# Lengthening the expert pipeline by one step: second- and third-layer lags and the routing-weight hand-off

A Trainium2 kernel in raw Bass, reviewed for correctness before it was run.

## The reference

~~~python
import numpy as np
import jax
import jax.numpy as jnp
def _softmax(x, axis=-1):
    return jax.nn.softmax(x, axis=axis)
def _gelu(x):
    return jax.nn.gelu(x, approximate=True)
def _silu(x):
    return jax.nn.silu(x)
def _sigmoid(x):
    return jax.nn.sigmoid(x)
def _layernorm(x, axis=-1, eps=1e-05):
    m = jnp.mean(x, axis=axis, keepdims=True)
    v = jnp.var(x, axis=axis, keepdims=True)
    return (x - m) / jnp.sqrt(v + eps)
def _scatter_add(tgt, idx, src, axis=0):
    return tgt.at[idx].add(src)
def _segment_sum(src, seg, n):
    return jax.ops.segment_sum(src, seg, n)
kernel_name = 'mk_adj_ffn_d1_adj_r2_4b586a'
def setup_inputs(seed: int=0):
    np.random.seed(seed)
    _w = jnp.asarray
    def _rec_inputs():
        import jax
        import jax.numpy as jnp
        _gk = jax.random.key(seed)
        x = -0.001547 + 1.001 * jax.random.normal(jax.random.fold_in(_gk, 1), (64, 128, 128), jnp.float32)
        _a = jax.random.bernoulli(jax.random.fold_in(_gk, 2), 0.015625, (64, 128, 128))
        _a = jnp.logical_or(_a, jnp.swapaxes(_a, -1, -2))
        _a = jnp.logical_or(_a, jnp.eye(128, dtype=bool))
        adj = _a.astype(jnp.int32)
        _nm = jnp.ones((64, 128), dtype=bool)
        nodemask = jnp.where(_nm, 1.0, 0.0).astype(jnp.float32)
        return (x, adj, nodemask)
    x, adj, nodemask = _rec_inputs()
    def _L0_gnn_setup():
        import jax, jax.numpy as jnp
        import numpy as np
        D_MODEL = 128
        NUM_REL = 40
        def _direction(x, W, Wg, b, bg, adj, rel_ids):
            h = x @ W.T
            g = h @ Wg.T
            vals = (h[:, :, None, :] + b) * jax.nn.sigmoid(g[:, :, None, :] + bg)
            onehot = (adj[..., None] == rel_ids).astype(h.dtype)
            return jnp.einsum('bnmr,bmrd->bnd', onehot, vals)
        key = jax.random.key(seed)
        ks = jax.random.split(key, 16)
        B, N, d = (2, 256, D_MODEL)
        s = 0.02
        inp = {'node': jax.random.normal(ks[0], (B, N, d), dtype=jnp.float32), 'node_mask': jnp.ones((B, N), dtype=jnp.float32), 'adj_mat': jax.random.randint(ks[1], (B, N, N), 0, 41, dtype=jnp.int32), 'W_fwd': jax.random.normal(ks[2], (d, d), dtype=jnp.float32) * s, 'W_bwd': jax.random.normal(ks[3], (d, d), dtype=jnp.float32) * s, 'W_loop': jax.random.normal(ks[4], (d, d), dtype=jnp.float32) * s, 'Wg_fwd': jax.random.normal(ks[5], (d, d), dtype=jnp.float32) * s, 'Wg_bwd': jax.random.normal(ks[6], (d, d), dtype=jnp.float32) * s, 'Wg_loop': jax.random.normal(ks[7], (d, d), dtype=jnp.float32) * s, 'b_fwd': jax.random.normal(ks[8], (NUM_REL - 1, d), dtype=jnp.float32) * s, 'b_bwd': jax.random.normal(ks[9], (NUM_REL - 1, d), dtype=jnp.float32) * s, 'b_loop': jax.random.normal(ks[10], (1, d), dtype=jnp.float32) * s, 'bg_fwd': jax.random.normal(ks[11], (NUM_REL - 1, d), dtype=jnp.float32) * s, 'bg_bwd': jax.random.normal(ks[12], (NUM_REL - 1, d), dtype=jnp.float32) * s, 'bg_loop': jax.random.normal(ks[13], (1, d), dtype=jnp.float32) * s}
        return inp
    _L0_gnn_all = _L0_gnn_setup()
    _L0_gnn_in = {k: v for k, v in _L0_gnn_all.items() if k in ('W_fwd', 'W_bwd', 'W_loop', 'Wg_fwd', 'Wg_bwd', 'Wg_loop', 'b_fwd', 'b_bwd', 'b_loop', 'bg_fwd', 'bg_bwd', 'bg_loop')}
    del _L0_gnn_all
    def _L0_ffn_setup():
        import jax, jax.numpy as jnp
        import numpy as np
        E, D, H, TOP_K = (6, 128, 128, 2)
        ROUTER_H = D // 2
        key = jax.random.key(seed)
        ks = jax.random.split(key, 12)
        s = 1.0 / np.sqrt(D)
        sh = 1.0 / np.sqrt(H)
        sr = 1.0 / np.sqrt(ROUTER_H)
        return {'features': jax.random.normal(ks[0], (8, 2048, D), dtype=jnp.float32), 'router_w1': jax.random.uniform(ks[1], (D, ROUTER_H), jnp.float32, -s, s), 'router_b1': jnp.zeros((ROUTER_H,), jnp.float32), 'router_w2': jax.random.uniform(ks[2], (ROUTER_H, E), jnp.float32, -sr, sr), 'router_b2': jnp.zeros((E,), jnp.float32), 'expert_w1': jax.random.uniform(ks[3], (E, D, H), jnp.float32, -s, s), 'expert_b1': jnp.zeros((E, H), jnp.float32), 'expert_w2': jax.random.uniform(ks[4], (E, H, H), jnp.float32, -sh, sh), 'expert_b2': jnp.zeros((E, H), jnp.float32), 'expert_w3': jax.random.uniform(ks[5], (E, H, D), jnp.float32, -sh, sh), 'expert_b3': jnp.zeros((E, D), jnp.float32)}
    _L0_ffn_all = _L0_ffn_setup()
    _L0_ffn_in = {k: v for k, v in _L0_ffn_all.items() if k in ('router_w1', 'router_b1', 'router_w2', 'router_b2', 'expert_w1', 'expert_b1', 'expert_w2', 'expert_b2', 'expert_w3', 'expert_b3')}
    del _L0_ffn_all
    return {'x': x, 'adj': adj, 'nodemask': nodemask, 'L0_gnn_W_fwd': _L0_gnn_in['W_fwd'], 'L0_gnn_W_bwd': _L0_gnn_in['W_bwd'], 'L0_gnn_W_loop': _L0_gnn_in['W_loop'], 'L0_gnn_Wg_fwd': _L0_gnn_in['Wg_fwd'], 'L0_gnn_Wg_bwd': _L0_gnn_in['Wg_bwd'], 'L0_gnn_Wg_loop': _L0_gnn_in['Wg_loop'], 'L0_gnn_b_fwd': _L0_gnn_in['b_fwd'], 'L0_gnn_b_bwd': _L0_gnn_in['b_bwd'], 'L0_gnn_b_loop': _L0_gnn_in['b_loop'], 'L0_gnn_bg_fwd': _L0_gnn_in['bg_fwd'], 'L0_gnn_bg_bwd': _L0_gnn_in['bg_bwd'], 'L0_gnn_bg_loop': _L0_gnn_in['bg_loop'], 'L0_ffn_router_w1': _L0_ffn_in['router_w1'], 'L0_ffn_router_b1': _L0_ffn_in['router_b1'], 'L0_ffn_router_w2': _L0_ffn_in['router_w2'], 'L0_ffn_router_b2': _L0_ffn_in['router_b2'], 'L0_ffn_expert_w1': _L0_ffn_in['expert_w1'], 'L0_ffn_expert_b1': _L0_ffn_in['expert_b1'], 'L0_ffn_expert_w2': _L0_ffn_in['expert_w2'], 'L0_ffn_expert_b2': _L0_ffn_in['expert_b2'], 'L0_ffn_expert_w3': _L0_ffn_in['expert_w3'], 'L0_ffn_expert_b3': _L0_ffn_in['expert_b3']}
def reference(x, adj, nodemask, L0_gnn_W_fwd, L0_gnn_W_bwd, L0_gnn_W_loop, L0_gnn_Wg_fwd, L0_gnn_Wg_bwd, L0_gnn_Wg_loop, L0_gnn_b_fwd, L0_gnn_b_bwd, L0_gnn_b_loop, L0_gnn_bg_fwd, L0_gnn_bg_bwd, L0_gnn_bg_loop, L0_ffn_router_w1, L0_ffn_router_b1, L0_ffn_router_w2, L0_ffn_router_b2, L0_ffn_expert_w1, L0_ffn_expert_b1, L0_ffn_expert_w2, L0_ffn_expert_b2, L0_ffn_expert_w3, L0_ffn_expert_b3):
    import jax
    import jax.numpy as jnp
    def _L0_gnn_ref(node, node_mask, adj_mat, W_fwd, W_bwd, W_loop, Wg_fwd, Wg_bwd, Wg_loop, b_fwd, b_bwd, b_loop, bg_fwd, bg_bwd, bg_loop):
        import jax, jax.numpy as jnp
        import numpy as np
        D_MODEL = 128
        NUM_REL = 40
        def _direction(x, W, Wg, b, bg, adj, rel_ids):
            h = x @ W.T
            g = h @ Wg.T
            vals = (h[:, :, None, :] + b) * jax.nn.sigmoid(g[:, :, None, :] + bg)
            onehot = (adj[..., None] == rel_ids).astype(h.dtype)
            return jnp.einsum('bnmr,bmrd->bnd', onehot, vals)
        rels = jnp.arange(2, NUM_REL + 1, dtype=adj_mat.dtype)
        rel1 = jnp.array([1], dtype=adj_mat.dtype)
        adj_t = jnp.swapaxes(adj_mat, -1, -2)
        out = _direction(node, W_fwd, Wg_fwd, b_fwd, bg_fwd, adj_mat, rels)
        out = out + _direction(node, W_bwd, Wg_bwd, b_bwd, bg_bwd, adj_t, rels)
        out = out + _direction(node, W_loop, Wg_loop, b_loop, bg_loop, adj_t, rel1)
        return jax.nn.relu(out)
    def _L0_ffn_ref(features, router_w1, router_b1, router_w2, router_b2, expert_w1, expert_b1, expert_w2, expert_b2, expert_w3, expert_b3):
        import jax, jax.numpy as jnp
        import numpy as np
        E, D, H, TOP_K = (6, 128, 128, 2)
        ROUTER_H = D // 2
        rh = jax.nn.relu(features @ router_w1 + router_b1)
        expert_logits = jax.nn.softmax(rh @ router_w2 + router_b2, axis=-1)
        top_w, top_i = jax.lax.top_k(expert_logits, TOP_K)
        routing_weights = jax.nn.softmax(top_w, axis=-1)
        h1 = jax.nn.relu(jnp.einsum('bsd,edh->bseh', features, expert_w1) + expert_b1)
        h2 = jax.nn.relu(jnp.einsum('bseh,ehf->bsef', h1, expert_w2) + expert_b2)
        expert_out = jnp.einsum('bsef,efo->bseo', h2, expert_w3) + expert_b3
        sel = jnp.take_along_axis(expert_out, top_i[:, :, :, None], axis=2)
        combined = jnp.sum(sel * routing_weights[..., None], axis=2)
        return combined
    x = x + _L0_gnn_ref(_layernorm(x, axis=-1), nodemask, adj, L0_gnn_W_fwd, L0_gnn_W_bwd, L0_gnn_W_loop, L0_gnn_Wg_fwd, L0_gnn_Wg_bwd, L0_gnn_Wg_loop, L0_gnn_b_fwd, L0_gnn_b_bwd, L0_gnn_b_loop, L0_gnn_bg_fwd, L0_gnn_bg_bwd, L0_gnn_bg_loop)
    x = x + _L0_ffn_ref(_layernorm(x, axis=-1), L0_ffn_router_w1, L0_ffn_router_b1, L0_ffn_router_w2, L0_ffn_router_b2, L0_ffn_expert_w1, L0_ffn_expert_b1, L0_ffn_expert_w2, L0_ffn_expert_b2, L0_ffn_expert_w3, L0_ffn_expert_b3)
    return x
_drawn_inputs = setup_inputs
def setup_inputs(seed=0):
    import zlib
    import numpy as np
    out = dict(_drawn_inputs(seed))
    spreads = {'L0_ffn_router_b1': (0.0, 0.1),
     'L0_ffn_router_b2': (0.0, 0.1),
     'L0_ffn_expert_b1': (0.0, 0.729),
     'L0_ffn_expert_b2': (0.0, 0.272),
     'L0_ffn_expert_b3': (0.0, 0.1)}
    factors = {'L0_gnn_Wg_loop': 7.093, 'L0_gnn_bg_loop': 22.013}
    for name, (base, spread) in spreads.items():
        noise = np.random.default_rng([zlib.crc32(name.encode()), seed]).standard_normal(out[name].shape)
        drawn = base * np.exp(spread * noise) if base else spread * noise
        out[name] = jnp.asarray(drawn.astype(out[name].dtype))
    for name, factor in factors.items():
        out[name] = (out[name] * factor).astype(out[name].dtype)
    return out
~~~

## The kernel before

This version passed the check below.

Parts that the change does not touch are left out, as marked.

~~~python
from contextlib import ExitStack
import concourse.bass as bass
from concourse import mybir
F32 = mybir.dt.float32
F32R = mybir.dt.float32r
I32 = mybir.dt.int32
ALU = mybir.AluOpType
ACT = mybir.ActivationFunctionType
AX = mybir.AxisListType
P = 128
GRAPHS = 64
GB = 4
TOK = GB * P
GROUPS = GRAPHS // GB
EXPERTS = 6
STEPS = EXPERTS
ROUTER_H = 64
RELS = 39
REL_CHUNK = 13
L2_LAG = 5
L3_LAG = 7
R1_RING = 6
R2_RING = 3
LN_EPS = 1e-5
BLK = 32
DMA = 16
def wait(eng, sem, value):
    if not (isinstance(value, int) and value <= 0):
        eng.wait_ge(sem, value)
def wait_apart(eng, sem, value, reached):
    if not isinstance(value, int):
        value = eng.snap(eng.to_reg(value))
    eng.wait_ge(reached, 1)
    wait(eng, sem, value)
def live(g):
    return not isinstance(g, int) or 0 <= g < GROUPS
def group_at(i, s, lag):
    return i + (s - lag) // EXPERTS
def pipeline(eng, iteration, run=0, ahead=2):
    last = (GROUPS - ahead) // 2
    for i in range(-2, 2):
        iteration(i, i + GROUPS * run, i % 2)
    with eng.Fori(1, last) as pair:
        for parity in range(2):
            i = pair * 2 + parity
            iteration(i, i + GROUPS * run, parity)
    for i in range(2 * last, GROUPS + 2):
        iteration(i, i + GROUPS * run, i % 2)
def adj_ffn_kernel(nc, x, adj, w_fwd, w_bwd, w_loop, wg_fwd, wg_bwd, wg_loop, b_fwd, b_bwd, b_loop,
                   bg_fwd, bg_bwd, bg_loop, router_w1, router_b1, router_w2, router_b2,
                   expert_w1, expert_b1, expert_w2, expert_b2, expert_w3, expert_b3, out):
    with ExitStack() as ctx:
        ctx.enter_context(nc.allow_non_contiguous_dma(reason="bias columns and rows of tokens"))
        def sb(name, shape, dt=F32):
            return ctx.enter_context(nc.sbuf_tensor(name, shape, dt))
        def sem(name):
            return ctx.enter_context(nc.semaphore(name))
        ident = sb("ident", [P, P])
        raw_w = [sb(f"raw_w{n}", [P, EXPERTS, P]) for n in range(3)]
        w_hi = [sb(f"w_hi{n}", [P, EXPERTS, P], F32R) for n in range(3)]
        w_lo = [sb(f"w_lo{n}", [P, EXPERTS, P], F32R) for n in range(3)]
        bias2 = sb("bias2", [P, EXPERTS])
        raw_b3 = sb("raw_b3", [P, P])
        b3_split = sb("b3_split", [P, P], F32R)
        select = sb("select", [P, EXPERTS, P], F32R)
        raw_b1 = sb("raw_b1", [P, EXPERTS, P])
        raw_router = sb("raw_router", [P, P])
        raw_router_b = sb("raw_router_b", [P, P])
        router_hi = sb("router_hi", [P, P], F32R)
        router_lo = sb("router_lo", [P, P], F32R)
        logit_w = sb("logit_w", [P, EXPERTS])
        logit_bias = sb("logit_bias", [P, EXPERTS])
        priority = sb("priority", [P, GB, EXPERTS])
        minus_half = sb("minus_half", [P, GB])
        raw_loop = sb("raw_loop", [P, 2, P])
        wg_t = sb("wg_t", [P, P])
        hg = sb("hg", [P, 2, P])
        hg_hi = sb("hg_hi", [P, 2, P], F32R)
        hg_lo = sb("hg_lo", [P, 2, P], F32R)
        raw_hg_b = sb("raw_hg_b", [P, 2, P])
        ones = sb("ones", [P, P])
        X = sb("X", [P, GROUPS * TOK])
        adj_in = sb("adj_in", [P, 2, TOK], I32)
        loop_edges = sb("loop_edges", [P, TOK], F32R)
        over_one = sb("over_one", [P, TOK])
        over_sum = sb("over_sum", [P, 2])
        over_all = sb("over_all", [P, 1])
        minus_one = sb("minus_one", [P, 1])
        stats = sb("stats", [P, 2, GB, 6])
        mean_var = sb("mean_var", [P, 2, GB, 2])
        var_eps = sb("var_eps", [P, 2, GB])
        rstd = sb("rstd", [P, 2, GB])
        spread = sb("spread", [P, 2, GB])
        centre = sb("centre", [P, 2, GB])
        xn = sb("xn", [P, 2, TOK])
        xg_hi = sb("xg_hi", [P, TOK], F32R)
        xg_lo = sb("xg_lo", [P, TOK], F32R)
        gate = sb("gate", [P, GB, P])
        vals = sb("vals", [P, GB, P])
        vals_hi = sb("vals_hi", [P, TOK], F32R)
        vals_lo = sb("vals_lo", [P, TOK], F32R)
        xf_hi = sb("xf_hi", [P, 2, TOK], F32R)
        xf_lo = sb("xf_lo", [P, 2, TOK], F32R)
        router_h = sb("router_h", [P, TOK])
        rt = {n: sb("rt_" + n, [P, GB, EXPERTS]) for n in
              ("z", "shifted", "exp", "p", "rest", "hit", "rank", "first", "second", "both", "diff", "tilt", "w")}
        rc = {n: sb("rc_" + n, [P, GB]) for n in
              ("max", "sum", "rsum", "p1", "p2", "best1", "best2", "gap", "tanh")}
        w_parts = sb("w_parts", [P, GB, P])
        w_blocks_f = w_parts[:, :, :].rearrange("p b (q c) -> p b q c", c=BLK)
        w_blocks = w_parts[:, :, :].bitcast(F32R).rearrange("p b (q c) -> p b q c", c=BLK)
# ... lines 112 to 133 left out
        ps_l1 = [ctx.enter_context(nc.psum_tensor(f"ps_l1_{n}", [P, TOK], F32)) for n in range(2)]
        ps_l2 = [ctx.enter_context(nc.psum_tensor(f"ps_l2_{n}", [P, TOK], F32)) for n in range(2)]
        ps_l3 = ctx.enter_context(nc.psum_tensor("ps_l3", [P, TOK], F32))
        ps_w = ctx.enter_context(nc.psum_tensor("ps_w", [P, TOK], F32))
        ps_side = ctx.enter_context(nc.psum_tensor("ps_side", [P, 2 * TOK], F32))
# ... lines 139 to 182 left out
        s_route_act = sem("s_route_act")
        s_w_t = sem("s_w_t")
        s_w_rows = sem("s_w_rows")
        s_l1 = sem("s_l1")
        s_r1_hi = sem("s_r1_hi")
# ... lines 188 to 221 left out
        GEN_STEPS = 5
        ROUTE = 24
# ... lines 224 to 233 left out
        N_PREP_HG = 7
        N_PREP_1, N_PREP = 8, 15
        N_CONST = 3 + EXPERTS + 2
        def loads(g):
            return DMA * (g // 2 + 1)
        def load_inputs(act):
            act.dma_start(raw_loop[:, 0], w_loop).then_inc(s_hg_loaded, DMA)
            act.dma_start(raw_loop[:, 1], wg_loop).then_inc(s_hg_loaded, DMA)
            act.dma_start(raw_hg_b[:, 0], b_loop[0].partition_broadcast(P)).then_inc(s_hg_loaded, DMA)
            act.dma_start(raw_hg_b[:, 1], bg_loop[0].partition_broadcast(P)).then_inc(s_hg_loaded, DMA)
            act.dma_start(raw_w[0][:, :, :], expert_w1.rearrange("e d f -> d e f")).then_inc(s_w1_loaded, DMA)
            act.dma_start(raw_b1[:, :, :], expert_b1.partition_broadcast(P)).then_inc(s_w1_loaded, DMA)
            for half in range(2):
                o = slice(half * ROUTER_H, (half + 1) * ROUTER_H)
                act.dma_start(raw_router[:, o], router_w1).then_inc(s_w1_loaded, DMA)
                act.dma_start(raw_router_b[:, o], router_b1.partition_broadcast(P)).then_inc(s_w1_loaded, DMA)
            for n, w in ((1, expert_w2), (2, expert_w3)):
                act.dma_start(raw_w[n][:, :, :], w.rearrange("e d f -> d e f")).then_inc(s_rest_loaded, DMA)
            act.dma_start(logit_bias[:, :], router_b2.partition_broadcast(P)).then_inc(s_rest_loaded, DMA)
            act.dma_start(bias2[:, :], expert_b2.rearrange("e h -> h e")).then_inc(s_rest_loaded, DMA)
            act.wait_ge(s_zeroed, 2)
            act.dma_start(logit_w[0:ROUTER_H], router_w2).then_inc(s_rest_loaded, DMA)
            for n in range(4):
                act.dma_start(raw_b3[n * BLK:n * BLK + EXPERTS], expert_b3).then_inc(s_rest_loaded, DMA)
        def sp_pipeline(sp, run):
            def load(g, parity):
                wait_apart(sp, s_ln1, g - 1, s_ident)
                wait(sp, s_edges, g - 1)
                wait(sp, s_over, g - 1)
                sp.dma_start(tok3(X_of(g)), x_v[:, bass.ds(g, 1)].rearrange("p g b d -> p (g b) d"))\
                    .then_inc(s_x_loaded[parity], DMA)
                sp.dma_start(tok3(adj_in[:, parity]), adj_v[:, bass.ds(g, 1)].rearrange("p g b d -> p (g b) d"))\
                    .then_inc(s_adj_loaded[parity], DMA)
            def iteration(i, n, parity):
                if run == 0 and live(i + 3):
                    load(i + 3, 1 - parity)
                if live(i - 2):
                    wait_apart(sp, s_final, n - 1, s_ident)
                    sp.dma_start(out_v[:, bass.ds(i - 2, 1)].rearrange("p g b d -> p (g b) d"), tok3(X_of(i - 2)))\
                        .then_inc(s_stored, DMA)
            if run == 0:
                sp.wait_ge(s_ident, 1)
                load(0, 0)
            pipeline(sp, iteration, run, ahead=4)
            sp.wait_ge(s_stored, DMA * GROUPS * (run + 1))
        def pool_constants(pool):
            nc.gpsimd.memset(ident[:, :], 0.0).then_inc(s_ident, 1)
            nc.gpsimd.memset(logit_w[:, :], 0.0).then_inc(s_zeroed, 1)
            nc.gpsimd.memset(raw_b3[:, :], 0.0).then_inc(s_zeroed, 1)
            pool.wait_ge(s_ident, 1)
            nc.gpsimd.affine_select(out=ident[:, :], in_=ident[:, :], compare_op=ALU.not_equal, fill=1.0,
                                    base=0, pattern=[[-1, P]], channel_multiplier=1).then_inc(s_ident, 1)
            nc.gpsimd.memset(minus_half[:, :], -0.5).then_inc(s_const, 1)
            nc.gpsimd.memset(ones[:, :], 1.0).then_inc(s_const, 1)
            nc.gpsimd.memset(w_parts[:, :, :], 0.0).then_inc(s_const, 1)
            for e in range(EXPERTS):
                nc.gpsimd.memset(priority[:, :, e:e + 1], float(EXPERTS - e)).then_inc(s_const, 1)
            nc.gpsimd.memset(minus_one[:, :], -1.0).then_inc(s_const, 1)
            nc.gpsimd.memset(over_all[:, :], 0.0).then_inc(s_const, 1)
            pool.wait_ge(s_const, 1)
        def pool_pipeline(pool, run):
            def rstd_of(norm, c, s_var, s_rstd, s_xn):
                pool.wait_ge(s_var, c + 1)
                wait(pool, s_xn, c)
                nc.gpsimd.tensor_tensor(rstd[:, norm], var_eps[:, norm], minus_half[:, :], ALU.pow)\
                    .then_inc(s_rstd, 1)
                pool.wait_ge(s_rstd, 3 * c + 1)
                nc.gpsimd.tensor_tensor(spread[:, norm], var_eps[:, norm], rstd[:, norm], ALU.mult)\
                    .then_inc(s_rstd, 1)
                pool.wait_ge(s_rstd, 3 * c + 2)
                nc.gpsimd.tensor_tensor(centre[:, norm], mean_var[:, norm, :, 0], spread[:, norm], ALU.subtract)\
                    .then_inc(s_rstd, 1)
            def iteration(i, n, parity):
                for s in range(STEPS):
                    if s == 1 and run == 0 and live(i + 2):
                        rstd_of(0, n + 2, s_ln1, s_rstd1, s_xn1)
                    if s == 1 and run == 0 and live(i + 1):
                        pool.wait_ge(s_vals_hi, n + 2)
                        wait(pool, s_agg, n + 1)
                        nc.gpsimd.tensor_tensor(tok3(vals_lo[:, :]), vals[:, :, :], tok3(vals_hi[:, :]).bitcast(F32),
                                                ALU.subtract).then_inc(s_vals_lo, 1)
                    if s == 4 and live(i + 1):
                        rstd_of(1, n + 1, s_ln2, s_rstd2, s_xn2)
                    if live(group_at(i, s, L2_LAG)):
                        k = EXPERTS * n + s - L2_LAG
                        r = s % R2_RING
                        pool.wait_ge(s_r2_hi, k + 1)
                        wait(pool, s_l3, k + 1 - R2_RING)
                        nc.gpsimd.tensor_tensor(r2_lo[:, r], v2[:, s % 2], r2_hi[:, r].bitcast(F32), ALU.subtract)\
                            .then_inc(s_r2_lo, 1)
            pipeline(pool, iteration, run)
        def act_pipeline(act, run):
            gnn = run == 0
            def iteration(i, n, parity):
                for s in range(STEPS):
                    if s == 1 and live(i - 2):
                        act.wait_ge(s_l3, EXPERTS * (n - 1))
                        wait(act, s_out_t, n - 2)
                        nc.scalar.activation(ffn_t[:, :], ps_l3[:, :], ACT.Copy).then_inc(s_ffn_t, 1)
                    if s == 0 and gnn and live(i + 1):
                        act.wait_ge(s_t1, n + 2)
                        wait(act, s_hg, n + 1)
                        nc.scalar.activation(xg_hi[:, :], ps_a, ACT.Copy).then_inc(s_xg_hi, 1)
                    if s == 0 and live(i):
                        act.wait_ge(s_rh, n + 1)
                        wait(act, s_logits, n)
                        nc.scalar.activation(router_h[:, :], ps_b, ACT.Relu).then_inc(s_router_h, 1)
                    if s == 1 and gnn and live(i + 1):
                        act.wait_ge(s_hg, n + 2)
                        wait(act, s_vals, n + 1)
                        nc.scalar.activation(gate[:, :, :], ps_hg[:, :, P:2 * P], ACT.Tanh, scale=0.5)\
                            .then_inc(s_gate, 1)
                    if s == 1 and live(i):
                        act.wait_ge(s_route, ROUTE * n + 3)
                        nc.scalar.activation(rt["exp"][:, :, :], rt["shifted"][:, :, :], ACT.Exp)\
                            .then_inc(s_route_act, 1)
                    if s == L2_LAG and live(i):
                        act.wait_ge(s_w_t, n + 1)
                        nc.scalar.activation(w_rows[:, :], ps_w[:, :], ACT.Copy).then_inc(s_w_rows, 1)
                    if s == 5 and live(i + 1):
                        act.wait_ge(s_t2, n + 2)
                        wait(act, s_l1, EXPERTS * n)
                        nc.scalar.activation(xf_hi[:, 1 - parity], ps_a, ACT.Copy).then_inc(s_xf_hi, 1)
                    if live(group_at(i, s, L2_LAG)):
                        e = (s - L2_LAG) % EXPERTS
                        k = EXPERTS * n + s - L2_LAG
                        act.wait_ge(s_l2, k + 1)
                        wait(act, s_v2, k - 1)
                        nc.scalar.activation(u2[:, s % 2], ps_l2[s % 2][:, :], ACT.Relu, bias=bias2[:, e:e + 1])\
                            .then_inc(s_u2, 1)
                    if live(i):
                        k = EXPERTS * n + s
                        act.wait_ge(s_l1, k + 1)
                        wait(act, s_l2, k + 1 - R1_RING)
                        nc.scalar.activation(r1_hi[:, s], ps_l1[s % 2][:, :], ACT.Relu).then_inc(s_r1_hi, 1)
                    if s == 1 and gnn and live(i + 1):
                        act.wait_ge(s_vals, n + 2)
                        wait(act, s_agg, n + 1)
                        nc.scalar.activation(tok3(vals_hi[:, :]), vals[:, :, :], ACT.Copy).then_inc(s_vals_hi, 1)
                    if live(group_at(i, s, L2_LAG)):
                        k = EXPERTS * n + s - L2_LAG
                        act.wait_ge(s_v2, k + 1)
                        wait(act, s_l3, k + 1 - R2_RING)
                        nc.scalar.activation(r2_hi[:, s % R2_RING], v2[:, s % 2], ACT.Copy).then_inc(s_r2_hi, 1)
                    if s == 2 and gnn and live(i + 2):
                        act.wait_ge(s_adj_loaded[parity], loads(i + 2))
                        wait(act, s_over, n + 2)
                        wait(act, s_over_all, n + 1)
                        nc.scalar.activation(over_one[:, :], adj_in[:, parity], ACT.Relu, bias=minus_one[:, :],
                                             accum_out=over_sum[:, parity:parity + 1]).then_inc(s_over, 1)
                    if s == 3 and live(i):
                        act.wait_ge(s_route, ROUTE * n + 18)
                        nc.scalar.activation(rc["tanh"][:, :], rc["gap"][:, :], ACT.Tanh, scale=0.5)\
                            .then_inc(s_route_act, 1)
            if run == 0:
                load_inputs(act)
                act.wait_ge(s_const, N_CONST)
                act.wait_ge(s_rest_loaded, DMA * N_REST)
            pipeline(act, iteration, run)
        def shift_and_split(dve, w, bias, ps, w_hi_, w_lo_, counter, done):
            nc.vector.tensor_tensor(bias, bias, ps, ALU.subtract).then_inc(counter, 1)
            dve.wait_ge(counter, done + 1)
            nc.vector.scalar_tensor_tensor(w, bias, 1.0 / P, w, ALU.mult, ALU.add).then_inc(counter, 1)
            dve.wait_ge(counter, done + 2)
            nc.vector.tensor_copy(w_hi_, w).then_inc(counter, 1)
            dve.wait_ge(counter, done + 3)
            nc.vector.tensor_tensor(w_lo_, w, w_hi_.bitcast(F32), ALU.subtract).then_inc(counter, 1)
        def prepare_hg(dve):
            v = nc.vector
            dve.wait_ge(s_hg_loaded, DMA * N_HG)
            dve.wait_ge(s_loop_t, 2)
            v.tensor_copy(wg_t[:, :], ps_l1[0][:, P:2 * P]).then_inc(s_prep_hg, 1)
            v.tensor_scalar(hg[:, 0], ps_l1[0][:, 0:P], 0.5, None, ALU.mult)
            v.tensor_scalar(raw_hg_b[:, 0], raw_hg_b[:, 0], 0.5, None, ALU.mult)
            dve.wait_ge(s_gate_w, 1)
            v.tensor_copy(hg[:, 1], ps_l1[1][:, 0:P]).then_inc(s_prep_hg, 2)
            dve.wait_ge(s_col_sums, 1)
            shift_and_split(dve, hg[:, :, :], raw_hg_b[:, :, :],
                            ps_l2[0][:, 0:2 * P].rearrange("p (a b) -> p a b", a=2),
                            hg_hi[:, :, :], hg_lo[:, :, :], s_prep_hg, 3)
        def prepare_first(dve):
            dve.wait_ge(s_w1_loaded, DMA * N_W1)
            dve.wait_ge(s_col_sums, 2)
            shift_and_split(dve, raw_router[:, :], raw_router_b[:, :], ps_w[:, 0:P], router_hi[:, :],
                            router_lo[:, :], s_prep, 0)
            half = EXPERTS // 2
            dve.wait_ge(s_col_sums, 3)
            for n in range(2):
                e = slice(n * half, (n + 1) * half)
                last = nc.vector.tensor_tensor(raw_b1[:, e], raw_b1[:, e],
                                               ps_l2[n][:, 0:half * P].rearrange("p (e f) -> p e f", e=half),
                                               ALU.subtract)
            last.then_inc(s_prep, 1)
            dve.wait_ge(s_prep, 5)
            nc.vector.scalar_tensor_tensor(raw_w[0][:, :, :], raw_b1[:, :, :], 1.0 / P, raw_w[0][:, :, :],
                                           ALU.mult, ALU.add).then_inc(s_prep, 1)
            dve.wait_ge(s_prep, 6)
            nc.vector.tensor_copy(w_hi[0][:, :, :], raw_w[0][:, :, :]).then_inc(s_prep, 1)
            dve.wait_ge(s_prep, 7)
            nc.vector.tensor_tensor(w_lo[0][:, :, :], raw_w[0][:, :, :], w_hi[0][:, :, :].bitcast(F32), ALU.subtract)\
                .then_inc(s_prep, 1)
        def prepare_rest(dve):
            v = nc.vector
            dve.wait_ge(s_rest_loaded, DMA * N_REST)
            for n in (1, 2):
                v.tensor_copy(w_hi[n][:, :, :], raw_w[n][:, :, :]).then_inc(s_prep, 1)
            v.tensor_copy(b3_split[:, :], raw_b3[:, :]).then_inc(s_prep, 1)
            v.tensor_tensor(select[:, :, :],
# ... lines 442 to 451 left out
        def dve_pipeline(dve, run):
            v = nc.vector
            gnn = run == 0
            def statistics(norm, g, c):
                for b in range(GB):
# ... lines 457 to 472 left out
            def route(c, first, last):
# ... lines 474 to 476 left out
                R = {name: t[:, :, :] for name, t in rt.items()}
# ... lines 478 to 507 left out
                for t in range(first, last + 1):
# ... lines 509 to 514 left out
                    if t == 23:
                        wait(dve, s_w_t, c)
                    if t not in (4, 19, 20):
                        wait(dve, s_route, ROUTE * c + t - 1)
                    steps[t]().then_inc(s_route, 1)
            def iteration(i, n, parity):
                def weigh(s):
                    if live(group_at(i, s, L2_LAG)):
                        k = EXPERTS * n + s - L2_LAG
                        dve.wait_ge(s_u2, k + 1)
                        dve.wait_ge(s_wb, k + 1)
# ... lines 526 to 565 left out
                if first_norm:
                    add_eps(0, n + 2, s_ln1)
                if run == 0 and isinstance(i, int) and i == -1:
                    prepare_first(dve)
                weigh(1)
# ... lines 571 to 578 left out
                routing(6, 6)
                if run == 0 and isinstance(i, int) and i == -1:
                    prepare_rest(dve)
                weigh(2)
# ... lines 583 to 588 left out
                for b in range(GB):
                    if first_norm:
                        normalise(0, i + 2, b, s_xn1)
                    routing(9 + b, 9 + b)
                if graph_conv:
                    dve.wait_ge(s_agg, n + 2)
                    v.scalar_tensor_tensor(X_of(i + 1), ps_a, 0.0, X_of(i + 1), ALU.max, ALU.add)\
                        .then_inc(s_x1, 1)
                routing(13, 13)
                if second_norm:
                    wait_apart(dve, s_rstd2, 3 * (n + 1), s_ident)
                    if gnn:
                        dve.wait_ge(s_x1, n + 2)
                    statistics(1, i + 1, n + 1)
                routing(14, 14)
                weigh(3)
                routing(15, 15)
                if second_norm:
                    aggregate(1, n + 1)
                routing(16, 16)
                low_part(3)
                routing(17, 17)
                if second_norm:
                    add_eps(1, n + 1, s_ln2)
                routing(18, 20)
                weigh(4)
                routing(21, 21)
                low_part(4)
                routing(22, 22)
                if isinstance(i, int) and i == GROUPS - 1 and gnn:
                    dve.wait_ge(s_over_sum, 1)
                    v.tensor_scalar(flag[:, :], ps_a[0:1, 0:1], 0.0, None, ALU.is_gt).then_inc(s_flag, 1)
                if second_norm:
                    dve.wait_ge(s_rstd2, 3 * (n + 2))
                    wait(dve, s_t2, n + 1)
                for b in range(GB):
                    if second_norm:
                        normalise(1, i + 1, b, s_xn2)
                    if b < 2:
                        routing(23 + b, 23 + b)
                if live(i - 2):
                    dve.wait_ge(s_out_t, n - 1)
                    v.tensor_tensor(X_of(i - 2), ps_b, X_of(i - 2), ALU.add).then_inc(s_final, 1)
                if second_norm:
                    dve.wait_ge(s_xf_hi, n + 2)
                    v.tensor_tensor(xf_lo[:, 1 - parity], ps_a, xf_hi[:, 1 - parity].bitcast(F32), ALU.subtract)\
                        .then_inc(s_xf_lo, 1)
                weigh(5)
                low_part(5)
            pipeline(dve, iteration, run)
        def pe_setup(pe):
            t = nc.tensor
            pe.wait_ge(s_hg_loaded, DMA * N_HG)
            pe.wait_ge(s_ident, 2)
            for n in range(2):
                t.transpose(ps_l1[0][:, n * P:(n + 1) * P], raw_loop[:, n], ident[:, :]).then_inc(s_loop_t, 1)
            pe.wait_ge(s_prep_hg, 1)
            t.matmul(ps_l1[1][:, 0:P], raw_loop[:, 0], wg_t[:, :], start=True, stop=True).then_inc(s_gate_w, 1)
            pe.wait_ge(s_const, 2)
            pe.wait_ge(s_prep_hg, 3)
            t.matmul(ps_l2[0][:, 0:2 * P], ones[:, :], hg[:, :, :].rearrange("p a b -> p (a b)"), start=True, stop=True)\
                .then_inc(s_col_sums, 1)
        def pe_column_sums(pe):
            t = nc.tensor
            pe.wait_ge(s_w1_loaded, DMA * N_W1)
            t.matmul(ps_w[:, 0:P], ones[:, :], raw_router[:, :], start=True, stop=True).then_inc(s_col_sums, 1)
            pe.wait_ge(s_prep_hg, N_PREP_HG)
            half = EXPERTS // 2
            for n in range(2):
                last = t.matmul(ps_l2[n][:, 0:half * P], ones[:, :],
                                raw_w[0][:, n * half:(n + 1) * half].rearrange("p e f -> p (e f)"),
                                start=True, stop=True)
            last.then_inc(s_col_sums, 1)
        def pe_pipeline(pe, run):
            t = nc.tensor
            gnn = run == 0
            def product(ps, w_hi_, w_lo_, x_hi, x_lo, start=True):
                t.matmul(ps, w_hi_, x_hi, start=start, stop=False)
                t.matmul(ps, w_lo_, x_hi, start=False, stop=False)
                return t.matmul(ps, w_hi_, x_lo, start=False, stop=True)
            def transpose4(ps, tile):
                for b in range(GB):
                    last = t.transpose(ps[:, b * P:(b + 1) * P], tile[:, b * P:(b + 1) * P], ident[:, :])
                return last
            def iteration(i, n, parity):
                for s in range(STEPS):
                    if live(group_at(i, s, L2_LAG)):
                        e = (s - L2_LAG) % EXPERTS
                        k = EXPERTS * n + s - L2_LAG
                        r = (s - L2_LAG) % R1_RING
                        if run == 0 and isinstance(i, int) and i == 0 and e == 0:
                            pe.wait_ge(s_prep, N_PREP)
                        pe.wait_ge(s_r1_lo, k + 1)
                        wait(pe, s_u2, k - 1)
                        product(ps_l2[s % 2][:, :], w_hi[1][:, e], w_lo[1][:, e], r1_hi[:, r], r1_lo[:, r])\
                            .then_inc(s_l2, 1)
                    if live(i):
                        k = EXPERTS * n + s
                        if s == 0:
                            pe.wait_ge(s_xf_lo, n + 1)
                        wait(pe, s_r1_lo, k - 1)
                        product(ps_l1[s % 2][:, :], w_hi[0][:, s], w_lo[0][:, s], xf_hi[:, parity], xf_lo[:, parity])\
                            .then_inc(s_l1, 1)
                    if live(group_at(i, s, L2_LAG)):
                        e = (s - L2_LAG) % EXPERTS
                        k = EXPERTS * n + s - L2_LAG
                        wait(pe, s_v2, k)
                        if e == 0:
                            pe.wait_ge(s_w_rows, n + 1)
                        if s == 1 and live(i):
                            pe.wait_ge(s_route, ROUTE * n + 1)
                        t.matmul(ps_w[:, :], select[:, e], w_rows[:, :], start=True, stop=True).then_inc(s_wb, 1)
                    if live(group_at(i, s, L3_LAG)):
                        e = (s - L3_LAG) % EXPERTS
                        k = EXPERTS * n + s - L3_LAG
                        r = (s - L3_LAG + L2_LAG) % R2_RING
                        if e == 0:
                            wait(pe, s_ffn_t, n - 1)
                            t.matmul(ps_l3[:, :], b3_split[:, :], w_rows[:, :], start=True, stop=False)
                        pe.wait_ge(s_r2_lo, k + 1)
                        t.matmul(ps_l3[:, :], w_hi[2][:, e], r2_hi[:, r], start=False, stop=False)
                        t.matmul(ps_l3[:, :], w_lo[2][:, e], r2_hi[:, r], start=False, stop=False)
                        t.matmul(ps_l3[:, :], w_hi[2][:, e], r2_lo[:, r], start=False, stop=e == EXPERTS - 1)\
                            .then_inc(s_l3, 1)
                    if s == 0 and gnn and live(i + 1):
                        pe.wait_ge(s_xg_lo, n + 2)
                        wait(pe, s_router_h, n + 1)
                        if not live(i):
                            pe.wait_ge(s_prep_hg, N_PREP_HG)
                        hi, lo = (h[:, :, :].rearrange("p a b -> p (a b)") for h in (hg_hi, hg_lo))
                        for b in range(GB):
                            o = slice(b * P, (b + 1) * P)
                            ps = ps_side[:, b * 2 * P:(b + 1) * 2 * P]
                            t.matmul(ps, xg_hi[:, o], hi, start=True, stop=False)
                            t.matmul(ps, xg_hi[:, o], lo, start=False, stop=False)
                            last = t.matmul(ps, xg_lo[:, o], hi, start=False, stop=True)
                        last.then_inc(s_hg, 1)
                    if s == 0 and run == 0 and isinstance(i, int) and i == -1:
                        pe_column_sums(pe)
                    if s == 0 and live(i):
                        pe.wait_ge(s_router_h, n + 1)
                        wait(pe, s_v2, EXPERTS * n - L2_LAG + 1)
                        for b in range(GB):
                            last = t.matmul(ps_w[:, b * EXPERTS:(b + 1) * EXPERTS], router_h[:, b * P:(b + 1) * P],
                                            logit_w[:, :], start=True, stop=True)
                        last.then_inc(s_logits, 1)
                    if s == 2 and gnn and live(i + 1):
                        pe.wait_ge(s_edges, n + 2)
                        pe.wait_ge(s_vals_lo, n + 2)
                        for b in range(GB):
                            o = slice(b * P, (b + 1) * P)
                            t.matmul(ps_a[:, o], loop_edges[:, o], vals_hi[:, o], start=True, stop=False)
                            last = t.matmul(ps_a[:, o], loop_edges[:, o], vals_lo[:, o], start=False, stop=True)
                        last.then_inc(s_agg, 1)
                    if s == 3 and isinstance(i, int) and i == GROUPS - 1 and gnn:
                        pe.wait_ge(s_over_all, GROUPS)
                        t.matmul(ps_a[0:1, 0:1], over_all[:, :], ones[:, 0:1], start=True, stop=True)\
                            .then_inc(s_over_sum, 1)
                    if s == 3 and live(i - 2):
                        pe.wait_ge(s_ffn_t, n - 1)
                        if not live(i + 1):
                            wait(pe, s_final, n - 2)
                        transpose4(ps_b, ffn_t).then_inc(s_out_t, 1)
                    if s == L2_LAG - 1 and live(i):
                        pe.wait_ge(s_route, ROUTE * (n + 1))
                        wait(pe, s_v2, EXPERTS * n)
                        transpose4(ps_w, w_parts[:, :, :].rearrange("p b c -> p (b c)")).then_inc(s_w_t, 1)
                    if s == 4 and live(i + 1):
                        pe.wait_ge(s_xn2, n + 2)
                        wait(pe, s_xf_lo, n + 1)
                        transpose4(ps_a, xn[:, 1]).then_inc(s_t2, 1)
                    if s == 5 and (live(i + 1) or (gnn and live(i + 2))):
                        wait(pe, s_xf_lo, n + 2)
                    if s == 5 and gnn and live(i + 2):
                        pe.wait_ge(s_xn1, n + 3)
                        transpose4(ps_a, xn[:, 0]).then_inc(s_t1, 1)
                    if s == 5 and live(i + 1):
                        if not live(i):
                            wait(pe, s_prep, N_PREP_1)
                        wait(pe, s_final, n - 1)
                        product(ps_b, router_hi[:, :], router_lo[:, :], xf_hi[:, 1 - parity], xf_lo[:, 1 - parity])\
                            .then_inc(s_rh, 1)
            pipeline(pe, iteration, run)
        DIRECTIONS = [
            (w_fwd, wg_fwd, b_fwd, bg_fwd, RELS // REL_CHUNK, REL_CHUNK, True, 0),
            (w_bwd, wg_bwd, b_bwd, bg_bwd, RELS // REL_CHUNK, REL_CHUNK, False, RELS // REL_CHUNK * GRAPHS),
            (w_loop, wg_loop, b_loop, bg_loop, 1, 1, False, 2 * (RELS // REL_CHUNK) * GRAPHS),
        ]
        VISITS = (2 * (RELS // REL_CHUNK) + 1) * GRAPHS
        def visits(eng, direction, visit, per_chunk=None):
            chunks, before = DIRECTIONS[direction][4], DIRECTIONS[direction][7]
            with eng.Fori(0, chunks) as chunk:
                if per_chunk is not None:
                    per_chunk(chunk)
                with eng.Fori(0, GRAPHS) as graph:
                    visit(chunk, graph, chunk * GRAPHS + graph + before)
        def chunks_before(direction):
            return DIRECTIONS[direction][7] // GRAPHS
        def general_sp(sp):
# ... lines 788 to 953 left out
_INS = ['x', 'adj'] + ['L0_gnn_' + n for n in (
# ... lines 955 to 958 left out
def kernel(**inputs):
# ... lines 960 to 964 left out
    for name in _INS:
        a = _np.ascontiguousarray(inputs[name])
        arrays[f"in_{name}_dram"] = a
        args.append(nc.dram_tensor(f"in_{name}_dram", a.shape, mybir.dt.from_np(a.dtype), kind="ExternalInput").ap())
    out = nc.dram_tensor("out_0_dram", (GRAPHS, P, P), F32, kind="ExternalOutput").ap()
# ... lines 970 to 973 left out
~~~

## The change

The second expert layer moves from five steps behind the first to six, and the third from seven to eight. Each iteration then runs second-layer experts 0 to 5 of the previous group, and the routing weights get one more step before first use. The dependent points move along: the evacuation of the third-layer sum, the copy of the weight rows, the wait on the prepared constants and the wait on `s_w_rows`. The arithmetic is meant to stay identical.

~~~diff
--- before.py
+++ after.py
@@ -16,10 +16,10 @@
 STEPS = EXPERTS
 ROUTER_H = 64
 RELS = 39
 REL_CHUNK = 13
-L2_LAG = 5
-L3_LAG = 7
+L2_LAG = 6
+L3_LAG = 8
 R1_RING = 6
 R2_RING = 3
 LN_EPS = 1e-5
 BLK = 32
@@ -325,9 +325,9 @@
         def act_pipeline(act, run):
             gnn = run == 0
             def iteration(i, n, parity):
                 for s in range(STEPS):
-                    if s == 1 and live(i - 2):
+                    if s == L3_LAG - EXPERTS and live(i - 2):
                         act.wait_ge(s_l3, EXPERTS * (n - 1))
                         wait(act, s_out_t, n - 2)
                         nc.scalar.activation(ffn_t[:, :], ps_l3[:, :], ACT.Copy).then_inc(s_ffn_t, 1)
                     if s == 0 and gnn and live(i + 1):
@@ -346,10 +346,10 @@
                     if s == 1 and live(i):
                         act.wait_ge(s_route, ROUTE * n + 3)
                         nc.scalar.activation(rt["exp"][:, :, :], rt["shifted"][:, :, :], ACT.Exp)\
                             .then_inc(s_route_act, 1)
-                    if s == L2_LAG and live(i):
-                        act.wait_ge(s_w_t, n + 1)
+                    if s == 0 and live(i - 1):
+                        act.wait_ge(s_w_t, n)
                         nc.scalar.activation(w_rows[:, :], ps_w[:, :], ACT.Copy).then_inc(s_w_rows, 1)
                     if s == 5 and live(i + 1):
                         act.wait_ge(s_t2, n + 2)
                         wait(act, s_l1, EXPERTS * n)
@@ -675,9 +675,9 @@
                     if live(group_at(i, s, L2_LAG)):
                         e = (s - L2_LAG) % EXPERTS
                         k = EXPERTS * n + s - L2_LAG
                         r = (s - L2_LAG) % R1_RING
-                        if run == 0 and isinstance(i, int) and i == 0 and e == 0:
+                        if run == 0 and isinstance(i, int) and k == 0:
                             pe.wait_ge(s_prep, N_PREP)
                         pe.wait_ge(s_r1_lo, k + 1)
                         wait(pe, s_u2, k - 1)
                         product(ps_l2[s % 2][:, :], w_hi[1][:, e], w_lo[1][:, e], r1_hi[:, r], r1_lo[:, r])\
@@ -693,9 +693,9 @@
                         e = (s - L2_LAG) % EXPERTS
                         k = EXPERTS * n + s - L2_LAG
                         wait(pe, s_v2, k)
                         if e == 0:
-                            pe.wait_ge(s_w_rows, n + 1)
+                            pe.wait_ge(s_w_rows, group_at(n, s, L2_LAG) + 1)
                         if s == 1 and live(i):
                             pe.wait_ge(s_route, ROUTE * n + 1)
                         t.matmul(ps_w[:, :], select[:, e], w_rows[:, :], start=True, stop=True).then_inc(s_wb, 1)
                     if live(group_at(i, s, L3_LAG)):
~~~

## The check

The check is the build for the chip, then a run in the instruction-level simulator with its race detector on. The run must end, and the outputs must be finite and agree with the reference within bounds. The ways it can end:

A. it passes
B. a data race: two accesses to the same memory (SBUF, PSUM or DRAM) that nothing orders, a PSUM bank conflict among them
C. a semaphore race: a wait that different increments can meet, or an increment or clear that is not ordered with a wait and can change what the wait sees
D. deadlock or hang: instructions wait on each other for ever, whether the build finds the cycle, the simulator stops, or the run times out
E. NaN or inf turns up in an output or on the way
F. wrong values: finite, but they differ from the reference by more than the check allows
G. a read of memory that was never written or still holds another tile's data, or an access out of bounds
H. the build refuses the kernel: no space, an operand or instruction that the hardware rules do not allow, or a check of the builder such as low-precision accumulation
I. the chip stops the program with an error

## The review, before the run

With lag 6, `group_at(i, s, 6)` is i-1 for every s, with e = s and k = 6n+s-6. With lag 8, layer 3 runs experts 4 and 5 of group i-2 at s = 0 and 1, then experts 0 to 3 of group i-1.

**First-layer ring.** This deserves the least trust, because six slots now carry a lag of six. At step s the PE reads slot s for k-6, and the same step's `r1_hi[:, s]` takes k. ACT waits `s_l2, k + 1 - R1_RING`, which is k-5, so layer 2 of k-6 has finished. The PE issues that product before the layer-1 product of k, so no cycle forms. The visible code does not show how `r1_lo` is written. Its input `r1_hi` of k comes after the same wait, so the slot is free by then.

**`ps_w`, in PE order.**
- At s=0, the e=0 broadcast waits `s_v2` ≥ 6n-6 and `s_w_rows` ≥ (n-1)+1 = n, so ACT has read the bank.
- The logits wait `EXPERTS * n - L2_LAG + 1` = 6n-5, which is weigh(0).
- The s=1 broadcast waits `ROUTE * n + 1`, so DVE has read the logits.
- The weight transpose now falls at s=5. It waits `s_route` ≥ 24(n+1) and `s_v2` ≥ 6n. weigh(5) is k=6n-1, so this is exactly the last DVE read.

The Trainium skill's PSUM page says that engines meeting in one bank and quadrant collide; every hand-over here has a wait.

**`w_rows`.** ACT rewrites it at s=0 after `act.wait_ge(s_w_t, n)`. The transpose that raises `s_w_t` follows all six broadcasts and the b3 matmul (s=2) of the older group in PE order. The skill's TensorE page says matmuls complete in program order, so the overwrite is safe. ACT makes 64 copies per run (i = 1 to 64), matching 64 transposes.

**Cycles around the transpose.** At s=5 the PE blocks on weigh(5). DVE reaches it after `s_out_t` (PE s=3) and `s_xf_hi` (ACT s=5, fed by `s_t2` from PE s=4). weigh(5) also needs the s=5 layer-2 product and broadcast, both issued before the transpose. In the next iteration ACT reaches the `w_rows` copy after `s_t1` and `s_rh`, both issued at PE s=5. No cycle.

**`ps_l3` and `ffn_t`.** Layer 3 of group i-2 ends at s=1 with count 6(n-1). The copy sits at `L3_LAG - EXPERTS` = 2, first in ACT's step. The PE's e=0 start matmul at s=2 waits `s_ffn_t` ≥ n-1. ACT's step 1 needs vals and weigh(1), which wait on nothing later than PE s=1. The output transpose at s=3 still follows.

**Second-layer rings.** The lag difference stays 2, so r = (s-2)%3 matches the writer. Parities of `u2`, `v2` and `ps_l2` follow s, and six is even.

**Start.** k == 0 occurs at i=1, s=0, inside the unrolled prologue. `isinstance` comes first, so a symbolic k is not tested. `s_prep` ≥ 15 therefore precedes the first use of `w_hi[1]`, `select` and `b3_split`. The i=0 transpose needs only `ident` and `w_parts`.

**Drain.** Group 63 runs layer 2 at i=64. Layer 3 ends at i=65, s=1, its copy is at s=2, and its transpose is at s=3. All lie within `GROUPS + 2`. Totals per run are unchanged, so run 1, with n offset by 64, starts from the same counts.

**Build and numerics.** No tile, shape or dtype changes. The symbolic expressions have forms already in use. Operations and accumulation order are the same. The remaining doubt is in the unshown part of `weigh` and the low-part code, if either hard-codes the old lag.

A 86%, B 4%, C 2%, D 4%, E 0.5%, F 1.5%, G 0.5%, H 1%, I 0.5%

Forecast: A

## The result

The version passed the check.

## An earlier try

An earlier version of this change deadlocked:

~~~text
DeadlockException: Deadlock detected!
simulate(): machine quiescent with 11 timeline(s) still parked — deadlock:
  core 0 I-1140: parked on SemWait { wait: SyncWait { sync_type: semaphore, id: 155, ant_name: Some("s_v2"), wait_mode: sem_ge_imm, wait_value: Some(1), wait_reg: None }, receive_overhead_ns: 8 }
  core 0 I-1142: parked on DeviceAcquire { device: Engine { engine: Activation, component: WAIT_STAGE }, role: OTHER, parts: DeviceParts { mask: 65535, mode: 0 } }
  core 0 I-2488: parked on SemWait { wait: SyncWait { sync_type: semaphore, id: 153, ant_name: Some("s_wb"), wait_mode: sem_ge_imm, wait_value: Some(1), wait_reg: None }, receive_overhead_ns: 7 }
  core 0 I-2490: parked on DeviceAcquire { device: Engine { engine: DVE, component: WAIT_STAGE }, role: OTHER, parts: DeviceParts { mask: 65535, mode: 0 } }
  core 0 I-2493: parked on DeviceAcquire { device: Engine { engine: DVE, component: WAIT_STAGE }, role: OTHER, parts: DeviceParts { mask: 65535, mode: 0 } }
  core 0 I-4821: parked on DeviceAcquire { device: Engine { engine: PE, component: WAIT_STAGE }, role: OTHER, parts: DeviceParts { mask: 65535, mode: 0 } }
[cut]
~~~

From that version to this one:

~~~diff
--- before.py
+++ after.py
@@ -670,37 +670,37 @@
                 for b in range(GB):
                     last = t.transpose(ps[:, b * P:(b + 1) * P], tile[:, b * P:(b + 1) * P], ident[:, :])
                 return last
             def iteration(i, n, parity):
                 for s in range(STEPS):
                     if live(group_at(i, s, L2_LAG)):
                         e = (s - L2_LAG) % EXPERTS
                         k = EXPERTS * n + s - L2_LAG
                         r = (s - L2_LAG) % R1_RING
-                        if run == 0 and isinstance(i, int) and i == 0 and e == 0:
+                        if run == 0 and isinstance(i, int) and k == 0:
                             pe.wait_ge(s_prep, N_PREP)
                         pe.wait_ge(s_r1_lo, k + 1)
                         wait(pe, s_u2, k - 1)
                         product(ps_l2[s % 2][:, :], w_hi[1][:, e], w_lo[1][:, e], r1_hi[:, r], r1_lo[:, r])\
                             .then_inc(s_l2, 1)
                     if live(i):
                         k = EXPERTS * n + s
                         if s == 0:
                             pe.wait_ge(s_xf_lo, n + 1)
                         wait(pe, s_r1_lo, k - 1)
                         product(ps_l1[s % 2][:, :], w_hi[0][:, s], w_lo[0][:, s], xf_hi[:, parity], xf_lo[:, parity])\
                             .then_inc(s_l1, 1)
                     if live(group_at(i, s, L2_LAG)):
                         e = (s - L2_LAG) % EXPERTS
                         k = EXPERTS * n + s - L2_LAG
                         wait(pe, s_v2, k)
                         if e == 0:
-                            pe.wait_ge(s_w_rows, n + 1)
+                            pe.wait_ge(s_w_rows, group_at(n, s, L2_LAG) + 1)
                         if s == 1 and live(i):
                             pe.wait_ge(s_route, ROUTE * n + 1)
                         t.matmul(ps_w[:, :], select[:, e], w_rows[:, :], start=True, stop=True).then_inc(s_wb, 1)
                     if live(group_at(i, s, L3_LAG)):
                         e = (s - L3_LAG) % EXPERTS
                         k = EXPERTS * n + s - L3_LAG
                         r = (s - L3_LAG + L2_LAG) % R2_RING
                         if e == 0:
                             wait(pe, s_ffn_t, n - 1)
~~~

## Which parts matter

Each of these was run through the same check:

- the change without its part at lines 20 to 21 (from `L2_LAG = 5`) of the kernel before: deadlocked ("DeadlockException: Deadlock detected! / simulate(): machine quiescent with 13 timeline(s) still parked — deadlock: /   core 0 I-1129: parked on SemWait { wait: SyncWait { sync_type: semaphore, id: 155, ant_name: Some("s_v2"), wait_mode: sem_ge_imm, wait_value: Some(1), wait_reg: None }, receive_overhead_ns: 8 }")
- the change without its part at lines 350 to 351 (from `if s == L2_LAG and live(i):`) of the kernel before: deadlocked ("DeadlockException: Deadlock detected! / simulate(): machine quiescent with 11 timeline(s) still parked — deadlock: /   core 0 I-1138: parked on SemWait { wait: SyncWait { sync_type: semaphore, id: 155, ant_name: Some("s_v2"), wait_mode: sem_ge_imm, wait_value: Some(1), wait_reg: None }, receive_overhead_ns: 8 }")
- the change without its part at lines 697 to 697 (from `pe.wait_ge(s_w_rows, n + 1)`) of the kernel before: deadlocked ("DeadlockException: Deadlock detected! / simulate(): machine quiescent with 11 timeline(s) still parked — deadlock: /   core 0 I-1140: parked on SemWait { wait: SyncWait { sync_type: semaphore, id: 155, ant_name: Some("s_v2"), wait_mode: sem_ge_imm, wait_value: Some(1), wait_reg: None }, receive_overhead_ns: 8 }")

## Why

**The weight-row hand-off.** PE writes the transposed routing weights into `ps_w` at step `L2_LAG - 1`, now s=5, and raises `s_w_t`. ACT copies them at s=0 of the next iteration, under `if s == 0 and live(i - 1):` and `act.wait_ge(s_w_t, n)`. That copy stands ahead of the step's `u2`, `r1_hi` and `r2_hi` work. At i=1 it brings `s_w_rows` to 1. PE's first broadcast, also at i=1, s=0, waits for `group_at(n, s, L2_LAG) + 1` = 0+1 = 1, so it goes through.

**The wait value.** The earlier try kept `n + 1`, which is 2 at i=1.
- PE stands at i=1, s=0 before the broadcast.
- DVE's first weighing needs `s_wb` ≥ 1, and that broadcast is the first to raise it. The log shows this wait.
- ACT, later in its own s=0, needs `s_v2` ≥ 1 for `r2_hi`, which that weighing raises. The log shows this too.
- The second copy is at ACT's i=2, s=0, behind that wait. It also needs PE's transpose at i=1, s=5, behind PE's own wait.

The run with only this line undone stops at the same `I-1140`.

**The copy's place.** Left at `if s == L2_LAG and live(i):`, the condition asks for s=6 in `range(STEPS)`, where s ends at 5. No copy is emitted, `s_w_rows` stays 0, and the same chain parks. That run deadlocked on `s_v2` ≥ 1.

**The lags.** With 5 and 7 restored, PE needs `s_w_rows` ≥ 1 at i=0, s=5. The copy that gives it is at ACT's i=1, s=0. ACT stops earlier, at i=0, s=5, on `s_v2` ≥ 1 for `r2_hi`. DVE waits for PE's broadcast, and PE waits for the copy behind ACT's wait. That run deadlocked as well. So undoing any one of these three parts alone deadlocks.

**Reuse of `w_rows` and `ps_w`.** At iteration i ACT overwrites the rows of group i-2. Their last readers are the broadcasts of iteration i-1, s=0 to 5, and the `b3_split` matmul at its s=2. All stand before the transpose in PE order, so `s_w_t` covers them. The transpose waits `wait(pe, s_v2, EXPERTS * n)`, which is the weighing of k=6n-1, done at the same s=5. The logits wait for 6n-5, the weighing of the s=0 broadcast. PE's next broadcast waits for `s_w_rows`, so ACT has left the bank.

**First-layer ring.** `wait(act, s_l2, k + 1 - R1_RING)` is k-5, so the product that read slot s for k-6 is finished before slot s is rewritten.

**Not isolated by a run.**
- `s == L3_LAG - EXPERTS` keeps the `ffn_t` copy one step after the last third-layer matmul, which is now at s=1. With the old s=1 the count would still be right. Whether it would stall or deadlock was not run.
- With the old condition in place of `k == 0`, the wait for `N_PREP` on `s_prep` would never be emitted, because layer 2 is not live at i=0. The earlier try had this gap too.
- `adj` holds only 0 and 1 here, so the overflow flag should be 0. Whether the second run of the pipeline executes depends on lines left out.

## On a chip

No chip run is shown. The Trainium skill's PSUM page says that hardware raises an error, rather than waiting, when two engines meet in one bank and quadrant. In the printed code the `ps_w` hand-overs rest on semaphore waits rather than timing; whether the longer lag is faster is shown by nothing here.

## The review in hindsight

The forecast was right. The deciding step was the count at s=0: `s_w_rows` ≥ (n-1)+1 = n, met by the copy that ACT makes in the same step. The earlier try and the run with that line undone both keep `n + 1` at this wait, and both deadlocked.

The review put its least trust in the first-layer ring. The shown failures all lie in the `w_rows` hand-off instead. For that hand-off the review checked safe reuse and looked for cycles around the transpose. It did not write out that the copy must come before ACT's `s_v2` wait of the same step, and that order in the code is what keeps the first broadcast from closing a cycle.

The closing statement about run 1 is sound on the counts, but the pass may not exercise it, since the inputs give no relation above 1.

## What to carry to other kernels

When a pipeline lag changes, recompute every wait value that names a group through the new lag, and follow the first trip with real numbers: one too many on the consumer's side deadlocked here. Look for conditions such as `s == LAG` that can no longer be true once the lag equals the step count, since a producer may vanish without any build error. When a hand-off moves to another step, place it in its engine's order and check that no wait ahead of it depends on its consumer.
